# Token mixing, gated decay attention and expert feed-forward block

A Trainium2 kernel in raw Bass, and a series of changes to it. Each change is traced through the code, then its result is given.

The kernel handles 64 sequences in G = 8 groups of 8, with five engine programs ordered against one another only by semaphores. In `turn(it, mix, att)` the engines run token mixing for group `it` if `mix` is set and chunked decay attention for group `it - 1` if `att` is set, so nine turns cover the eight groups. The tensor engine writes the PSUM banks `TB` and `QB`; the vector and scalar engines empty them, and GpSimd does further elementwise work in SBUF. In attention, chunks of 128 positions are scanned into `NC_`, weighted through `ND` and `lam`, and joined in `HR3`. A router then weights eight experts, and the sync engine stores the result.

## The inputs

The reference program's inputs, by name, type and shape:

~~~text
x: float32 [64, 4, 256]
L0_tok_W1: float32 [64, 4]
L0_tok_b1: float32 [64]
L0_tok_W2: float32 [64, 64]
L0_tok_b2: float32 [64]
L0_tok_W3: float32 [64, 4]
L0_tok_b3: float32 [64]
L0_tok_W4: float32 [64, 64]
L0_tok_b4: float32 [64]
L0_attn_Wq: float32 [64, 64]
L0_attn_bq: float32 [64]
L0_attn_Wk: float32 [64, 64]
L0_attn_bk: float32 [64]
L0_attn_Wv: float32 [64, 64]
L0_attn_bv: float32 [64]
L0_attn_Wg: float32 [64, 192]
L0_attn_bg: float32 [192]
L0_attn_input_bias: float32 [64]
L0_attn_norm_scale: float32 [64]
L0_ffn_Wr: float32 [64, 8]
L0_ffn_br: float32 [8]
L0_ffn_W1: float32 [8, 64, 64]
L0_ffn_b1: float32 [8, 64]
L0_ffn_g1: float32 [8, 64]
L0_ffn_be1: float32 [8, 64]
L0_ffn_m1: float32 [8, 64]
L0_ffn_v1: float32 [8, 64]
L0_ffn_W2: float32 [8, 64, 64]
L0_ffn_b2: float32 [8, 64]
L0_ffn_g2: float32 [8, 64]
L0_ffn_be2: float32 [8, 64]
L0_ffn_m2: float32 [8, 64]
L0_ffn_v2: float32 [8, 64]
L0_ffn_Wo: float32 [8, 64, 64]
L0_ffn_bo: float32 [8, 64]
~~~

## The kernel

This version passes the check below. Parts that the changes do not touch are left out, as marked.

~~~python
from contextlib import ExitStack
import concourse.bass as bass
from concourse import mybir
F32 = mybir.dt.float32
ALU = mybir.AluOpType
ACT = mybir.ActivationFunctionType
AX_X = mybir.AxisListType.X
P = 128
D = 64
T = 256
NB = 64
GB = 8
SB = GB // 2
G = NB // GB
PC = SB * T
HC = PC // 2
C = 128
REF = 0.45
E = 8
EP = E // 2
UW = T + 1
FC = 512
NFC = NB // 2 * T // FC
TOK_EPS, RMS_EPS, BN_EPS = 1e-5, 1e-8, 1e-3
ROWS = ["tok_b1", "tok_b2", "tok_b3", "tok_b4", "bq", "bk", "bv", "bgi", "bgf", "bgo", "input_bias", "norm_scale"]
BN_ROWS = ["b1", "g1", "be1", "m1", "v1", "b2", "g2", "be2", "m2", "v2"]
NR = len(BN_ROWS) * EP + len(ROWS)
def build(nc, x, tok_W1, tok_b1, tok_W2, tok_b2, tok_W3, tok_b3, tok_W4, tok_b4, Wq, bq, Wk, bk, Wv, bv,
          Wg, bg, input_bias, norm_scale, Wr, br, W1, b1, g1, be1, m1, v1, W2, b2, g2, be2, m2, v2, Wo, bo, out):
    with ExitStack() as ctx:
        def sb(name, shape):
            return ctx.enter_context(nc.sbuf_tensor(name, shape, F32))
        def sem(name):
            return ctx.enter_context(nc.semaphore(name))
# ... lines 35 to 57 left out
        HH = sb("HH", [P, NB // 2 * T])
# ... lines 59 to 61 left out
        X = sb("X", [4, GB * T])
        A = sb("A", [P, GB * T])
        CT = sb("CT", [P, PC])
        Z = sb("Z", [P, GB * T])
        U = sb("U", [P, GB * UW])
        UF = sb("UF", [P, GB * UW])
        SQ = sb("SQ", [P, PC])
        XC = sb("XC", [P, PC])
        RS_FS = sb("RS_FS", [P, PC])
        LF = sb("LF", [P, PC])
        LI = sb("LI", [P, PC])
        K_NN = sb("K_NN", [P, PC])
        KZ = sb("KZ", [P, 2, PC])
        Q = sb("Q", [P, PC])
        V = sb("V", [P, PC])
        EO = sb("EO", [P, PC])
        M = sb("M", [P, SB * UW])
        IS_HR = sb("IS_HR", [P, PC])
        NC_ = sb("NC_", [P, PC])
        ND = sb("ND", [P, PC])
        UT = sb("UT", [P, PC])
        AT = sb("AT", [P, GB, 3 * C])
        lam = sb("lam", [P, GB])
        zeros = sb("zeros", [P, C])
        ones = sb("ones", [P, 1])
        side = sb("side", [P, 2])
        H1 = [A[:, 0:1024].rearrange("p (s c) -> p s c", s=2), A[:, 1024:2048].rearrange("p (s c) -> p s c", s=2)]
        H2 = [Z[:, 0:1024].rearrange("p (s c) -> p s c", s=2), Z[:, 1024:2048].rearrange("p (s c) -> p s c", s=2)]
        WM = AT[:, 0:4, 0:T]
        BOW = LF[:, 0:T]
# ... lines 92 to 97 left out
        RES = [XC[:, 0:512], XC[:, 512:1024]]
        OUTT = [V[:, 512 * f:512 * f + 512].rearrange("p (s n c) -> p s n c", s=2, n=2) for f in range(2)]
        TB = [ctx.enter_context(nc.psum_tensor(f"TB{j}", [P, 512], F32)) for j in range(4)]
        QB = [ctx.enter_context(nc.psum_tensor(f"QB{j}", [P, 512], F32)) for j in range(4)]
# ... lines 102 to 110 left out
        def hs(h):
            return slice(HC * h, HC * h + HC)
        def tc(j):
            return slice(512 * j, 512 * j + 512)
        def rowsof(ap, c=T):
            return ap.rearrange("p (n c) -> p n c", c=c)
        def hh(a, h):
            return HH[:, bass.ds(a * PC + HC * h, HC)]
        def xn2(a, h):
            return XN2[:, bass.ds(a * PC + HC * h, HC)]
        def col(name):
            i = len(BN_ROWS) * EP + ROWS.index(name)
            return cols[:, i:i + 1]
        def bn_cols(name):
            i = BN_ROWS.index(name) * EP
            return cols[:, i:i + EP]
# ... lines 127 to 158 left out
        N_MIX, N_ATT, N_FFN, N_ROWS, N_BN = 6, 12, 11, 24, 10
        block = ctx.enter_context(nc.Block())
        @block.sync
        def _(sp):
            def load_x(g):
                return sp.dma_start(X[:, :].rearrange("d (b l) -> d b l", l=T),
                                    x[bass.ds(g * GB, GB)].rearrange("b d l -> d b l"))
            load_x(0).then_inc(x_in, 16)
            with nc.allow_non_contiguous_dma(reason="weights of 64 x 4"):
                sp.dma_start(wac[:, 0:D], tok_W1.rearrange("o d -> d o")).then_inc(mix_loaded, 16)
                sp.dma_start(wac[:, D:P], tok_W3.rearrange("o d -> d o")).then_inc(mix_loaded, 16)
            sp.wait_ge(w_cleared, 1)
            for h in range(2):
                sp.dma_start(w2_raw[half[h], D * h:D * h + D], tok_W2).then_inc(mix_loaded, 16)
                sp.dma_start(w4_raw[:, D * h:D * h + D], tok_W4).then_inc(mix_loaded, 16)
            for n, v in (("tok_b1", tok_b1), ("tok_b2", tok_b2), ("tok_b3", tok_b3), ("tok_b4", tok_b4), ("bq", bq),
                         ("bk", bk), ("bv", bv), ("bgi", bg[0:D]), ("bgf", bg[D:2 * D]), ("bgo", bg[2 * D:3 * D]),
                         ("input_bias", input_bias), ("norm_scale", norm_scale)):
                i = len(BN_ROWS) * EP + ROWS.index(n)
                for h in range(2):
                    sp.dma_start(rows[i:i + 1, D * h:D * h + D],
                                 v.rearrange("(a d) -> a d", a=1)).then_inc(rows_loaded, 16)
            with sp.Fori(1, G) as g:
                sp.wait_ge(s["ac_mm"], 4 * g)
                load_x(g).then_inc(x_in, 16)
            ov = out.rearrange("(g s f n) (p r) d -> g s f p n (r d)", g=G, s=2, f=2, n=2, r=2)
            with sp.Fori(0, G) as g:
                for f in range(2):
                    for k in range(2):
                        sp.wait_ge(b["tr_out"], 4 * g + 2 * f + k + 1)
                        sp.dma_start(ov[bass.ds(g, 1), k, f].rearrange("a p n c -> (a p) n c"),
                                     OUTT[f][:, k]).then_inc(b["stored"], 16)
            sp.wait_ge(b["stored"], 16 * 4 * G)
        @block.gpsimd
        def _(pool):
            nc.gpsimd.memset(w2_raw[:, :], 0.0).then_inc(w_cleared, 1)
            nc.gpsimd.memset(ident[:, :], 0.0).then_inc(id_ready, 1)
            pool.wait_ge(id_ready, 1)
            nc.gpsimd.affine_select(out=ident[:, :], in_=ident[:, :], compare_op=ALU.not_equal, fill=1.0, base=0,
                                    pattern=[[-1, P]], channel_multiplier=1).then_inc(id_ready, 1)
            nc.gpsimd.memset(wproj[:, :, :], 0.0).then_inc(w_cleared, 1)
            nc.gpsimd.memset(fw1[:, :, :, :], 0.0).then_inc(w_cleared, 1)
            nc.gpsimd.memset(fw2[:, :, :], 0.0).then_inc(w_cleared, 1)
            nc.gpsimd.memset(U3[:, :, 0:1], 0.0).then_inc(cleared, 1)
            nc.gpsimd.memset(UF[:, :], 0.0).then_inc(cleared, 1)
            nc.gpsimd.memset(M3[:, :, 0:1], 0.0).then_inc(cleared, 1)
            nc.gpsimd.memset(feat[:, :], 0.0).then_inc(cleared, 1)
            nc.gpsimd.memset(zeros[:, :], 0.0).then_inc(cleared, 1)
            nc.gpsimd.memset(ones_row[:, :], 1.0).then_inc(cleared, 1)
            nc.gpsimd.memset(ones[:, :], 1.0).then_inc(cleared, 1)
            nc.gpsimd.memset(causal[:, :], 1.0).then_inc(mask_ready, 1)
            pool.wait_ge(mask_ready, 1)
            for c in (0, 2):
                v = causal[:, C * c:C * c + C]
                nc.gpsimd.affine_select(out=v, in_=v, compare_op=ALU.is_ge, fill=0.0, base=0,
                                        pattern=[[1, C]], channel_multiplier=-1).then_inc(mask_ready, 1)
            pool.wait_ge(w_cleared, 4)
            for i, v in enumerate((b1, g1, be1, m1, v1, b2, g2, be2, m2, v2)):
                pool.dma_start(rows[i * EP:(i + 1) * EP, :],
                               v.rearrange("(p e) h -> p (e h)", e=2)).then_inc(bn_loaded, 16)
            w2v = W2.rearrange("(p two) h k -> two h p k", two=2)
            wov = Wo.rearrange("(p two) h d -> two h p d", two=2)
            for h in range(2):
                pool.dma_start(fw1[half[h], h, :, :].rearrange("d p (e h) -> d (p e) h", e=2),
                               W1.rearrange("e d h -> d e h")).then_inc(ffn_loaded, 16)
                pool.dma_start(fw2[half[h], :, D * h:D * h + D], w2v[h]).then_inc(ffn_loaded, 16)
                pool.dma_start(fwo[half[h], :, :], wov[h]).then_inc(ffn_loaded, 16)
                pool.dma_start(wr[half[h], :], Wr).then_inc(ffn_loaded, 16)
                pool.dma_start(bo_w[:, D * h:D * h + D], bo).then_inc(ffn_loaded, 16)
            pool.dma_start(br_row[:, :], br.rearrange("(a e) -> a e", a=1)).then_inc(ffn_loaded, 16)
            pool.wait_ge(cleared, 7)
            pool.wait_ge(side_ready, 4)
            def attention(a):
                pool.wait_ge(s["k_out"], 2 * a + 2)
                pool.wait_ge(s["at_mm"], GB * a)
                for k in range(2):
                    nc.gpsimd.tensor_tensor(KZ[:, k, :], K_NN[:, :], side[:, k:k + 1].to_broadcast([P, PC]), ALU.mult).then_inc(s["kz_out"], 1)
                pool.wait_ge(s["m_out"], SB * a + SB)
                nc.gpsimd.tensor_tensor(rowsof(LF[:, :]), rowsof(LF[:, :]), M3[:, :, 0:T], ALU.add)\
                    .then_inc(s["t1_out"], 1)
                nc.gpsimd.tensor_tensor(rowsof(LI[:, :]), rowsof(LI[:, :]), M3[:, :, 1:UW], ALU.subtract)\
                    .then_inc(s["lg_out"], 1)
                pool.wait_ge(s["t1_out"], a + 1)
                nc.gpsimd.tensor_tensor(rowsof(LF[:, :]), rowsof(LF[:, :]), M3[:, :, 1:UW], ALU.subtract)\
                    .then_inc(s["lf2_out"], 1)
                pool.wait_ge(s["o_out"], 2 * a + 2)
                nc.gpsimd.tensor_tensor(EO[:, :], EO[:, :], ones[:, :].to_broadcast([P, PC]), ALU.add).then_inc(s["o1_out"], 1)
                pool.wait_ge(s["is_out"], a + 1)
                nc.gpsimd.tensor_tensor(IS_HR[:, :], IS_HR[:, :], K_NN[:, :], ALU.mult).then_inc(s["ik_out"], 1)
                pool.wait_ge(s["nd_out"], a + 1)
                nc.gpsimd.tensor_tensor(LI[:, :], LI[:, :], ND[:, :], ALU.add).then_inc(s["ar_out"], 1)
                for h in range(2):
                    pool.wait_ge(s["eu_out"], a + 1)
                    pool.wait_ge(s["v_out"], 2 * a + h + 1)
                    nc.gpsimd.tensor_tensor(V[:, hs(h)], V[:, hs(h)], LI[:, hs(h)], ALU.mult)\
                        .then_inc(s["u_out"], 1)
                for h in range(2):
                    pool.wait_ge(s["nn_out"], SB * a + 2 * h + 2)
                    nc.gpsimd.tensor_tensor(K_NN[:, hs(h)], K_NN[:, hs(h)], Q[:, hs(h)], ALU.mult)\
                        .then_inc(s["nq_out"], 1)
                for h in range(2):
                    pool.wait_ge(s["rr_out"], 2 * a + h + 1)
                    nc.gpsimd.tensor_tensor(RS_FS[:, hs(h)], IS_HR[:, hs(h)], RS_FS[:, hs(h)], ALU.mult)\
                        .then_inc(s["y_out"], 1)
                for n in range(SB):
                    pool.wait_ge(s["xn2_out"], 2 * a + n // 2 + 1)
                    pool.wait_ge(s["feat_out"], SB * a + n)
                    nc.gpsimd.tensor_tensor(feat[:, :], feat[:, :], XN2[:, bass.ds(a * PC + T * n, T)], ALU.add)\
                        .then_inc(s["feat_out"], 1)
            attention(0)
            with pool.Fori(1, G) as a:
                attention(a)
            pool.wait_ge(b["bo_out"], 1)
            def residual(g):
                for f in range(2):
                    pool.wait_ge(b["res"], 2 * g)
                    nc.gpsimd.tensor_tensor(rowsof(R1[f]), rowsof(hh(g, f)),
                                            BOW.unsqueeze(1).to_broadcast([P, 2, T]), ALU.add).then_inc(b["res_a"], 1)
            residual(0)
            with pool.Fori(1, G) as g:
                residual(g)
        @block.scalar
        def _(act):
            act.wait_ge(w_cleared, 2)
            for i, w in enumerate((Wg[:, D:2 * D], Wg[:, 0:D], Wk, Wq, Wv, Wg[:, 2 * D:3 * D])):
                for h in range(2):
                    act.dma_start(wproj[half[h], i, D * h:D * h + D], w).then_inc(att_loaded, 16)
# ... lines 286 to 288 left out
            act.wait_ge(bn_ln, 2)
            nc.scalar.activation(bn_s[:, :, :], bn_s[:, :, :], ACT.Exp, scale=-0.5).then_inc(bn_rs, 1)
            act.wait_ge(derived, 5)
            def relu(it, k, js):
                for i, j in enumerate(js):
                    act.wait_ge(s["mix_add"], 28 * it + 4 * k + i + 1)
                    nc.scalar.activation(U3[:, 2 * j:2 * j + 2, 1:UW], Z3[:, 2 * j:2 * j + 2, :], ACT.Relu)\
                        .then_inc(s["mix_relu"], 1)
            def turn(it, mix, att):
# ... lines 298 to 355 left out
                if att:
                    act.wait_ge(s["lg_out"], a + 1)
                    nc.scalar.activation(IS_HR[:, :], LI[:, :], ACT.Exp).then_inc(s["is_out"], 1)
                    act.wait_ge(s["lf2_out"], a + 1)
                    nc.scalar.activation(RS_FS[:, :], LF[:, :], ACT.Exp).then_inc(s["fs_out"], 1)
                if mix:
                    relu(it, 4, range(4))
                if att:
                    act.wait_ge(s["ar_out"], a + 1)
                    nc.scalar.activation(LI[:, :], LI[:, :], ACT.Exp).then_inc(s["eu_out"], 1)
                    nc.scalar.activation(ND[:, :], ND[:, :], ACT.Exp, scale=-1.0).then_inc(s["et_out"], 1)
                    act.wait_ge(s["lam_in"], 2 * a + 2)
                    nc.scalar.activation(lam[:, :], lam[:, :], ACT.Exp).then_inc(s["lam_out"], 1)
                if mix:
                    relu(it, 5, range(4))
                if att:
                    for h in range(2):
                        act.wait_ge(s["ut_mm"], 2 * a + h + 1)
                        nc.scalar.activation(UT[:, hs(h)], QB[2 + h][:, :], ACT.Identity).then_inc(s["ut_out"], 1)
# ... lines 375 to 384 left out
                                             ACT.Relu).then_inc(s["uf_out"], 1)
                if att:
                    act.wait_ge(s["lam_out"], a + 1)
                    for n in range(SB):
                        act.wait_ge(s["av_mm"], SB * a + n + 1)
                        nc.scalar.activation(SQ[:, C * n:C * n + C], QB[n][:, C:2 * C], ACT.Identity,
                                             scale=lam[:, 2 * n:2 * n + 1]).then_inc(s["tmp_out"], 1)
                if mix:
                    for h in range(2):
                        act.wait_ge(s["fin_add"], 2 * it + h + 1)
                        nc.scalar.activation(hh(it, h), Z[:, hs(h)], ACT.Relu, bias=c_bias).then_inc(s["h1_out"], 1)
                if att:
                    for h in range(2):
                        act.wait_ge(s["o_h"], 2 * a + h + 1)
                        nc.scalar.activation(SQ[:, hs(h)], IS_HR[:, hs(h)], ACT.Square).then_inc(s["sqo_out"], 1)
                    for h in range(2):
                        act.wait_ge(s["rms_mm"], 2 * a + h + 1)
# ... lines 402 to 407 left out
                    for h in range(2):
                        act.wait_ge(s["l2c_mm"], 2 * a + h + 1)
                        nc.scalar.activation(SQ[:, hs(h)], QB[2 + h][:, :], ACT.Square).then_inc(s["sq2_out"], 1)
                    for h in range(2):
                        act.wait_ge(s["var2_mm"], 2 * a + h + 1)
                        nc.scalar.activation(RS_FS[:, hs(h)], QB[h][:, :], ACT.Ln, bias=TOK_EPS)\
                            .then_inc(s["rs2_ln"], 1)
                    for h in range(2):
                        act.wait_ge(s["rs2_ln"], 2 * a + h + 1)
                        nc.scalar.activation(RS_FS[:, hs(h)], RS_FS[:, hs(h)], ACT.Exp, scale=-0.5)\
                            .then_inc(s["rs2_out"], 1)
            turn(0, True, False)
            turn(1, True, True)
            with act.Fori(2, G) as it:
                turn(it, True, True)
            turn(G, False, True)
            for t in range(2):
                act.wait_ge(b["nmx"], 1)
                nc.scalar.activation(wx[:, t, :], QB[t][:, 0:E], ACT.Exp, bias=wmx[:, t:t + 1],
                                     accum_out=wsm[:, t:t + 1]).then_inc(b["ex"], 1)
            act.wait_ge(bn_ready, 7)
            def h1(g, t):
                for k in range(2):
                    act.wait_ge(b["l1_mm"], 16 * g + 2 * t + k + 1)
                    nc.scalar.activation(H1[t % 2][:, k, :], TB[k][:, :], ACT.Relu, bias=bn_t[:, 0, t % EP:t % EP + 1],
                                         scale=bn_s[:, 0, t % EP:t % EP + 1]).then_inc(b["h1"], 1)
            def h2(g, t):
                for k in range(2):
                    act.wait_ge(b["l2_mm"], 16 * g + 2 * t + k + 1)
                    nc.scalar.activation(H2[t % 2][:, k, :], TB[2 + k][:, :], ACT.Relu,
                                         bias=bn_t[:, 1, t % EP:t % EP + 1],
                                         scale=bn_s[:, 1, t % EP:t % EP + 1]).then_inc(b["h2"], 1)
            def experts(g):
                for t in range(2 * EP + 1):
                    if t < 2 * EP:
                        h1(g, t)
                    if t >= 1:
                        h2(g, t - 1)
            experts(0)
            with act.Fori(1, G) as g:
                experts(g)
        @block.tensor
        def _(pe):
            pe.wait_ge(id_ready, 2)
            pe.wait_ge(mix_loaded, 16 * N_MIX)
            pe.transpose(TB[0][:, 0:P], w2_raw[:, :], ident[:, :]).then_inc(setup_mm, 1)
            pe.transpose(TB[1][:, 0:D], w4_raw[:, :], ident[0:D, 0:D]).then_inc(setup_mm, 1)
            pe.wait_ge(rows_loaded, 16 * N_ROWS)
            pe.wait_ge(bn_loaded, 16 * N_BN)
            pe.transpose(TB[2][:, 0:NR], rows[:, :], ident[0:NR, 0:NR]).then_inc(setup_mm, 1)
            pe.wait_ge(setup_out, 3)
            pe.wait_ge(cleared, 7)
            pe.wait_ge(mats, 9)
            pe.wait_ge(att_loaded, 16 * N_ATT)
            def layer(it, k, js):
                for i, j in enumerate(js):
                    pe.wait_ge(s["mix_relu"], 28 * it + 4 * k + j + 1)
                    if k == 0:
                        pe.wait_ge(s["c_out"], 4 * it + j + 1)
                    pe.matmul(TB[j][:, :], w2T[:, :], U3[:, 2 * j:2 * j + 2, 0:T], start=True, stop=True)\
                        .then_inc(s["mix_mm"], 1)
            def project(a, p):
                freed = ("xc_out", "rs_ln", "f_out", "i_out", "k_out", "q_out")[p]
                for h in range(2):
                    if p == 0:
                        pe.wait_ge(s["xn_out"], 2 * a + h + 1)
                    pe.wait_ge(s[freed], 2 * a + h + 1)
                    pe.matmul(QB[(2 * p + h) % 4][:, :], wproj[:, p, :], XC[:, hs(h)], start=True, stop=True)\
                        .then_inc(s["proj_mm"], 1)
            def scores(a, bs):
                for bb in bs:
                    k, n = bb // SB, bb % SB
                    if bb == 0:
                        pe.wait_ge(s["kz_out"], 2 * a + 2)
                        pe.wait_ge(s["q_out"], 2 * a + 2)
                    if bb < 2:
                        pe.wait_ge(s["v_out"], 2 * a + bb + 1)
                    elif bb < 4:
                        pe.wait_ge(s["o_out"], 2 * a + bb - 1)
                    else:
                        pe.wait_ge(s["at_out"], GB * a + bb - 3)
                    pe.matmul(QB[bb % 4][:, 0:T], KZ[:, k, T * n:T * n + C], Q[:, T * n:T * n + T],
                              start=True, stop=True)
                    pe.matmul(QB[bb % 4][:, T:T + C], KZ[:, k, T * n + C:T * n + T], Q[:, T * n + C:T * n + T],
                              start=True, stop=True).then_inc(s["at_mm"], 1)
            def turn(it, mix, att):
# ... lines 494 to 569 left out
                if att:
                    pe.wait_ge(s["hr_out"], SB * a + SB)
                    for h in range(2):
                        pe.wait_ge(s["sqo_out"], 2 * a + h + 1)
# ... lines 574 to 579 left out
                    for h in range(2):
                        pe.wait_ge(s["sq2_out"], 2 * a + h + 1)
                        pe.wait_ge(s["rr_ln"], 2 * a + h + 1)
                        pe.matmul(QB[h][:, :], mean_mat[:, :], SQ[:, hs(h)], start=True, stop=True)\
                            .then_inc(s["var2_mm"], 1)
            turn(0, True, False)
            turn(1, True, True)
            with pe.Fori(2, G) as it:
                turn(it, True, True)
            turn(G, False, True)
            pe.wait_ge(ffn_loaded, 16 * N_FFN)
            pe.wait_ge(s["feat_out"], SB * G)
            pe.wait_ge(bn_ready, 8)
            pe.wait_ge(s["rs2_ln"], 2 * G)
            for t in range(2):
                pe.matmul(QB[t][:, 0:E], feat[:, P * t:P * t + P], wr[:, :], start=True, stop=False)
                pe.matmul(QB[t][:, 0:E], ones_row[:, :], br_row[:, :], start=False, stop=True)\
                    .then_inc(b["lg_mm"], 1)
            for t in range(2):
# ... lines 599 to 610 left out
            def l1(g, t):
                for k in range(2):
                    pe.wait_ge(b["h1"], 16 * g + 2 * t)
                    pe.matmul(TB[k][:, :], fw1[:, k, t % EP, :], xn2(g, t // EP), start=True, stop=True)\
                        .then_inc(b["l1_mm"], 1)
            def l2(g, t):
                for k in range(2):
                    pe.wait_ge(b["h1"], 16 * g + 2 * t + k + 1)
                    pe.wait_ge(b["h2"], 16 * g + 2 * t)
                    pe.matmul(TB[2 + k][:, :], fw2[:, t % EP, :], H1[t % 2][:, k, :], start=True, stop=True)\
                        .then_inc(b["l2_mm"], 1)
            def l3(g, t):
                f, p = t // EP, t % EP
                pe.wait_ge(b["res"], 2 * g)
                pe.wait_ge(b["hw"], 16 * g + 2 * t + 2)
                for k in range(2):
                    mm = pe.matmul(QB[f][half[k], :], fwo[:, p, :], H2[t % 2][:, k, :],
                                   start=(p == 0), stop=(p == EP - 1))
                if p == EP - 1:
                    mm.then_inc(b["l3_mm"], 1)
            def turn_out(g, f):
                pe.wait_ge(b["res"], 2 * g + f + 1)
                pe.wait_ge(b["tr_out"], 4 * g)
                for n in range(2):
                    for r in range(2):
                        mm = pe.transpose(QB[2 + f][:, P * (2 * n + r):P * (2 * n + r) + P],
                                          RES[f][:, T * n + r:T * n + T:2], ident[:, :])
                mm.then_inc(b["tr_mm"], 1)
            def experts(g):
                for t in range(2 * EP + 2):
                    if t < 2 * EP:
                        l1(g, t)
                    if 1 <= t <= 2 * EP:
                        l2(g, t - 1)
                    if t >= 2:
                        l3(g, t - 2)
                    if t == EP + 3:
                        turn_out(g, 0)
                turn_out(g, 1)
            experts(0)
            with pe.Fori(1, G) as g:
                experts(g)
        @block.vector
        def _(dve):
            for k in range(2):
                for h in range(2):
                    nc.vector.memset(side[half[h], k:k + 1], float(h == k)).then_inc(side_ready, 1)
            for m, v in ((mean_mat, 1.0 / D), (sum_mat, 1.0)):
                for h in range(2):
                    nc.vector.memset(m[half[h], D * h:D * h + D], v).then_inc(mats, 1)
                    nc.vector.memset(m[half[h], D * (1 - h):D * (1 - h) + D], 0.0).then_inc(mats, 1)
            dve.wait_ge(mats, 8)
            dve.wait_ge(id_ready, 2)
            nc.vector.tensor_tensor(center_mat[:, :], ident[:, :], mean_mat[:, :], ALU.subtract).then_inc(mats, 1)
            for i, (dst, src) in enumerate(((w2T[:, :], TB[0][:, 0:P]), (w4T[:, :], TB[1][:, 0:D]),
                                            (cols[:, :], TB[2][:, 0:NR]))):
                dve.wait_ge(setup_mm, i + 1)
                nc.vector.tensor_copy(dst, src).then_inc(setup_out, 1)
            dve.wait_ge(setup_out, 3)
            nc.vector.tensor_scalar(neg_bf, col("bgf"), -1.0, None, ALU.mult).then_inc(derived, 1)
            nc.vector.tensor_scalar(bias_i, col("bgi"), col("input_bias"), 0.2, ALU.add, ALU.mult).then_inc(derived, 1)
            nc.vector.tensor_scalar(neg_bo, col("bgo"), -1.0, None, ALU.mult).then_inc(derived, 1)
            nc.vector.tensor_tensor(a_bias, col("tok_b1"), col("tok_b2"), ALU.add).then_inc(derived, 1)
            nc.vector.scalar_tensor_tensor(out=c_bias, in0=col("tok_b4"), scalar=2.0, in1=col("tok_b3"),
# ... lines 675 to 680 left out
            nc.vector.tensor_tensor(bn_t[:, :, :], bn_t[:, :, :], bn_s[:, :, :], ALU.mult).then_inc(bn_ready, 1)
            dve.wait_ge(bn_ready, 5)
            for i, ben in enumerate(("be1", "be2")):
                nc.vector.tensor_tensor(bn_t[:, i, :], bn_t[:, i, :], bn_cols(ben), ALU.add).then_inc(bn_ready, 1)
            dve.wait_ge(ffn_loaded, 16 * N_FFN)
            nc.vector.tensor_scalar(wr[:, :], wr[:, :], 1.0 / NB, None, ALU.mult).then_inc(bn_ready, 1)
            dve.wait_ge(cleared, 7)
            dve.wait_ge(mask_ready, 3)
            def add(it, k, js):
                for i, j in enumerate(js):
                    dve.wait_ge(s["mix_mm"], 28 * it + 4 * k + i + 1)
                    nc.vector.tensor_tensor(Z[:, tc(j)], TB[j][:, :], A[:, tc(j)], ALU.add).then_inc(s["mix_add"], 1)
            def scores(a, bs):
                for bb in bs:
                    dve.wait_ge(s["at_mm"], GB * a + bb + 1)
                    nc.vector.tensor_tensor(AT[:, bb, :], QB[bb % 4][:, 0:3 * C], causal[:, :], ALU.mult)\
                        .then_inc(s["at_out"], 1)
            def turn(it, mix, att):
                a = it - 1
                if mix:
                    dve.wait_ge(s["fin_add"], 2 * it)
                    for j in range(4):
                        dve.wait_ge(s["ac_mm"], 4 * it + j + 1)
                        nc.vector.tensor_copy(CT[half[j // 2], 512 * (j % 2):512 * (j % 2) + 512], TB[j][half[1], :])\
                            .then_inc(s["c_out"], 1)
                if att:
                    dve.wait_ge(s["xn2_out"], 2 * a)
                    for h in range(2):
                        dve.wait_ge(s["sq_out"], 2 * a + h + 1)
                        nc.vector.tensor_copy(XC[:, hs(h)], QB[h][:, :]).then_inc(s["xc_out"], 1)
                if mix:
                    add(it, 0, range(4))
                if att:
# ... lines 714 to 731 left out
                if att:
                    dve.wait_ge(s["i_out"], 2 * a + 2)
                    nc.vector.tensor_scalar(LI[:, :], LI[:, :], 1.0, None, ALU.add).then_inc(s["li_a"], 1)
                    dve.wait_ge(s["li_a"], a + 1)
                    nc.vector.reciprocal(LI[:, :], LI[:, :]).then_inc(s["li_b"], 1)
# ... lines 737 to 744 left out
                    for n in range(SB):
                        nc.vector.tensor_tensor_scan(M3[:, n, 1:UW], LF[:, T * n:T * n + T], LI[:, T * n:T * n + T],
                                                     0.0, ALU.add, ALU.max).then_inc(s["m_out"], 1)
                if mix:
                    add(it, 3, range(4))
                if att:
                    scores(a, range(0, 4))
                    dve.wait_ge(s["lf2_out"], a + 1)
                    for n in ("nd_out", "ends_out", "g_out"):
                        dve.wait_ge(s[n], a)
                    dve.wait_ge(s["lam_in"], 2 * a)
                    for c in range(GB):
                        nc.vector.tensor_tensor_scan(NC_[:, C * c:C * c + C], LF[:, C * c:C * c + C], zeros[:, :],
                                                     0.0, ALU.add, ALU.min).then_inc(s["nc_out"], 1)
                    dve.wait_ge(s["nc_out"], GB * a + GB)
                    nc.vector.scalar_tensor_tensor(out=ND3, in0=NC3[:, :, C - 1:C].to_broadcast([P, GB, C]), scalar=REF,
                                                   in1=NC3, op0=ALU.mult, op1=ALU.subtract).then_inc(s["nd_out"], 1)
                    nc.vector.tensor_scalar(lam[:, 0:GB:2].unsqueeze(2), NC3[:, 0:GB:2, C - 1:C], 1.0 - REF, None,
                                            ALU.mult).then_inc(s["lam_in"], 1)
                    nc.vector.tensor_scalar(lam[:, 1:GB:2].unsqueeze(2), NC3[:, 1:GB:2, C - 1:C], REF, None,
                                            ALU.mult).then_inc(s["lam_in"], 1)
                    nc.vector.tensor_copy(decay_ends[:, bass.ds(a * GB, GB)].unsqueeze(2), NC3[:, :, C - 1:C])\
                        .then_inc(s["ends_out"], 1)
                if mix:
                    add(it, 4, range(4))
                if att:
                    scores(a, range(4, 8))
# ... lines 772 to 774 left out
                    for n in range(SB):
                        r = slice(T * n, T * n + T)
                        nc.vector.tensor_tensor_scan(K_NN[:, r], RS_FS[:, r], IS_HR[:, r], 0.0, ALU.mult, ALU.add)\
                            .then_inc(s["nn_out"], 1)
                if mix:
                    add(it, 5, range(4))
                if att:
                    dve.wait_ge(s["den_out"], 2 * a + 2)
                    dve.wait_ge(s["o1_out"], a + 1)
                    nc.vector.scalar_tensor_tensor(out=EO[:, :], in0=K_NN[:, :], scalar=1e-6, in1=EO[:, :],
                                                   op0=ALU.max, op1=ALU.mult).then_inc(s["g_a"], 1)
                if mix:
                    add(it, 6, (0, 2, 1, 3))
                if att:
                    dve.wait_ge(s["g_a"], a + 1)
                    nc.vector.reciprocal(EO[:, :], EO[:, :]).then_inc(s["g_b"], 1)
                    dve.wait_ge(s["g_b"], a + 1)
                    dve.wait_ge(s["et_out"], a + 1)
                    nc.vector.tensor_tensor(EO[:, :], EO[:, :], ND[:, :], ALU.mult).then_inc(s["g_out"], 1)
                    dve.wait_ge(s["nn_out"], SB * a + SB)
                    for n in range(SB):
                        dve.wait_ge(s["tmp_out"], SB * a + n + 1)
                        nc.vector.scalar_tensor_tensor(out=HR3[:, n, C:T], in0=SQ[:, C * n:C * n + C],
                                                       scalar=lam[:, 2 * n + 1:2 * n + 2], in1=QB[n][:, T:T + C],
                                                       op0=ALU.mult, op1=ALU.add)\
                            .then_inc(s["hr_a"], 1)
                        nc.vector.tensor_copy(HR3[:, n, 0:C], QB[n][:, 0:C]).then_inc(s["hr_out"], 1)
                    dve.wait_ge(s["g_out"], a + 1)
                    for h in range(2):
                        dve.wait_ge(s["hr_out"], SB * a + 2 * h + 2)
                        dve.wait_ge(s["hr_a"], SB * a + 2 * h + 2)
                        nc.vector.tensor_tensor(IS_HR[:, hs(h)], IS_HR[:, hs(h)], EO[:, hs(h)], ALU.mult)\
                            .then_inc(s["o_h"], 1)
                if mix:
                    for h in range(2):
                        dve.wait_ge(s["fin_mm"], 2 * it + h + 1)
                        nc.vector.tensor_tensor(Z[:, hs(h)], TB[h][:, :], CT[:, hs(h)], ALU.add)\
                            .then_inc(s["fin_add"], 1)
                if att:
                    for h in range(2):
# ... lines 815 to 821 left out
                    for h in range(2):
                        dve.wait_ge(s["xc2_out"], 2 * a + h + 1)
                        dve.wait_ge(s["rs2_out"], 2 * a + h + 1)
                        nc.vector.tensor_tensor(xn2(a, h), XC[:, hs(h)], RS_FS[:, hs(h)], ALU.mult)\
                            .then_inc(s["xn2_out"], 1)
            turn(0, True, False)
            turn(1, True, True)
            with dve.Fori(2, G) as it:
                turn(it, True, True)
            turn(G, False, True)
            for t in range(2):
                dve.wait_ge(b["lg_mm"], t + 1)
                nc.vector.tensor_reduce(wmx[:, t:t + 1], QB[t][:, 0:E], AX_X, ALU.max).then_inc(b["mx"], 1)
            dve.wait_ge(b["mx"], 2)
            nc.vector.tensor_scalar(wmx, wmx, -1.0, None, ALU.mult).then_inc(b["nmx"], 1)
            dve.wait_ge(b["ex"], 2)
            nc.vector.reciprocal(wrc, wsm).then_inc(b["rc"], 1)
# ... lines 839 to 842 left out
            for t in range(2):
                dve.wait_ge(b["wn"], t + 1)
                nc.vector.tensor_copy(wb[:, t, :].rearrange("p (e c) -> p e c", c=D),
                                      wn[:, t, :].unsqueeze(2).to_broadcast([P, E, D])).then_inc(b["wb"], 1)
            dve.wait_ge(b["w_mm"], 1)
            for p in range(EP):
# ... lines 849 to 853 left out
            def weigh(g, t):
                for k in range(2):
                    dve.wait_ge(b["h2"], 16 * g + 2 * t + k + 1)
                    v = rowsof(H2[t % 2][:, k, :])
                    nc.vector.tensor_tensor(v, v, WM[:, t % EP, :].unsqueeze(1).to_broadcast([P, 2, T]), ALU.mult)\
                        .then_inc(b["hw"], 1)
            def finish(g, f):
                dve.wait_ge(b["l3_mm"], 2 * g + f + 1)
                dve.wait_ge(b["res_a"], 2 * g + f + 1)
                dve.wait_ge(b["tr_mm"], 2 * g)
                nc.vector.tensor_tensor(RES[f], QB[f][:, :], R1[f], ALU.add).then_inc(b["res"], 1)
            def token_major(g, f):
                dve.wait_ge(b["tr_mm"], 2 * g + f + 1)
                dve.wait_ge(b["stored"], 64 * g)
                for k in range(2):
                    nc.vector.tensor_copy(OUTT[f][:, k].rearrange("p n (r d) -> p (n r) d", r=2),
                                          QB[2 + f][:, :].rearrange("p (m k d) -> p m k d", k=2, d=D)[:, :, k, :])\
                        .then_inc(b["tr_out"], 1)
            def experts(g):
                for t in range(2 * EP):
                    weigh(g, t)
                    if t == EP:
                        finish(g, 0)
                    if t == EP + 2:
                        token_major(g, 0)
                finish(g, 1)
                token_major(g, 1)
            experts(0)
            with dve.Fori(1, G) as g:
                experts(g)
_INS = ["x", "tok_W1", "tok_b1", "tok_W2", "tok_b2", "tok_W3", "tok_b3", "tok_W4", "tok_b4",
        "attn_Wq", "attn_bq", "attn_Wk", "attn_bk", "attn_Wv", "attn_bv", "attn_Wg", "attn_bg",
        "attn_input_bias", "attn_norm_scale", "ffn_Wr", "ffn_br", "ffn_W1", "ffn_b1", "ffn_g1", "ffn_be1",
        "ffn_m1", "ffn_v1", "ffn_W2", "ffn_b2", "ffn_g2", "ffn_be2", "ffn_m2", "ffn_v2", "ffn_Wo", "ffn_bo"]
def kernel(**inputs):
    import numpy as np
# ... lines 890 to 893 left out
    for name in _INS:
        a = np.ascontiguousarray(inputs[name if name == "x" else "L0_" + name])
        arrays["in_" + name] = a
        args.append(nc.dram_tensor("in_" + name, a.shape, mybir.dt.from_np(a.dtype), kind="ExternalInput").ap())
    result = nc.dram_tensor("result", (NB, T, D), F32, kind="ExternalOutput").ap()
# ... lines 899 to 902 left out
~~~

## The check

Each version is built for the chip and then run in the instruction-level simulator with its race detector on. The run must end, and the outputs must be finite and agree with the reference within bounds. A version can fail by a data race (a PSUM bank conflict among them), a semaphore race, a deadlock, NaN or inf, wrong values, a read of memory that it has not written, or a refusal by the build. The simulator fills memory that was never written with NaN and refuses most reads of bytes that still belong to an earlier tile.

## Change 1, to the kernel above

~~~diff
--- before.py
+++ after.py
@@ -750,9 +750,8 @@
                 if att:
                     scores(a, range(0, 4))
                     dve.wait_ge(s["lf2_out"], a + 1)
-                    for n in ("nd_out", "ends_out", "g_out"):
+                    for n in ("nd_out", "lam_in", "ends_out", "g_out"):
                         dve.wait_ge(s[n], a)
-                    dve.wait_ge(s["lam_in"], 2 * a)
                     for c in range(GB):
                         nc.vector.tensor_tensor_scan(NC_[:, C * c:C * c + C], LF[:, C * c:C * c + C], zeros[:, :],
                                                      0.0, ALU.add, ALU.min).then_inc(s["nc_out"], 1)
~~~

The change folds the separate wait on `lam_in` at `2 * a` into the loop over `nd_out`, `ends_out` and `g_out`, so that it now waits for `a`. Two things are to be checked: whether both `lam` writes of the previous turn have finished reading `NC3` before the scans overwrite `NC_`, and whether both columns sets of `lam` are free of readers when they are rewritten.

`lam_in` rises by two a turn, one for each `tensor_scalar` into `lam`, so the folded wait asks for half of the increments posted before turn `a`. In turn `a - 1` the scalar engine's `act.wait_ge(s["lam_in"], 2 * a + 2)` demands the full `2 * a` before the Exp of `lam`. That Exp posts `lam_out`, which gates the four `SQ` activations, and the vector engine takes `dve.wait_ge(s["tmp_out"], SB * a + n + 1)` for each of the four. The vector engine therefore leaves turn `a - 1` with both `lam` writes complete, and their reads of `NC3` end before the scans write `NC_`.

The even columns of `lam` are read by those four `SQ` activations, so the same `tmp_out` waits retire them. The odd columns are read by the four `scalar_tensor_tensor` instructions into `HR3[:, n, C:T]`, which post `hr_a`. At `h = 1`, `dve.wait_ge(s["hr_a"], SB * a + 2 * h + 2)` collects all four. All eight columns are free of readers when turn `a` rewrites them.

Verdict: it passes the check.

Result: the version passed the check.

## Change 2, on top of change 1

~~~diff
--- before.py
+++ after.py
@@ -15,7 +15,7 @@
 PC = SB * T
 HC = PC // 2
 C = 128
-REF = 0.45
+LAYERS = 8
 E = 8
 EP = E // 2
 UW = T + 1
@@ -81,7 +81,7 @@
         ND = sb("ND", [P, PC])
         UT = sb("UT", [P, PC])
         AT = sb("AT", [P, GB, 3 * C])
-        lam = sb("lam", [P, GB])
+        lam = sb("lam", [P, SB])
         zeros = sb("zeros", [P, C])
         ones = sb("ones", [P, 1])
         side = sb("side", [P, 2])
@@ -364,8 +364,8 @@
                     act.wait_ge(s["ar_out"], a + 1)
                     nc.scalar.activation(LI[:, :], LI[:, :], ACT.Exp).then_inc(s["eu_out"], 1)
                     nc.scalar.activation(ND[:, :], ND[:, :], ACT.Exp, scale=-1.0).then_inc(s["et_out"], 1)
-                    act.wait_ge(s["lam_in"], 2 * a + 2)
-                    nc.scalar.activation(lam[:, :], lam[:, :], ACT.Exp).then_inc(s["lam_out"], 1)
+                    act.wait_ge(s["lam_in"], a + 1)
+                    nc.scalar.activation(lam[:, :], lam[:, :], ACT.Exp, scale=0.5).then_inc(s["lam_out"], 1)
                 if mix:
                     relu(it, 5, range(4))
                 if att:
@@ -388,7 +388,7 @@
                     for n in range(SB):
                         act.wait_ge(s["av_mm"], SB * a + n + 1)
                         nc.scalar.activation(SQ[:, C * n:C * n + C], QB[n][:, C:2 * C], ACT.Identity,
-                                             scale=lam[:, 2 * n:2 * n + 1]).then_inc(s["tmp_out"], 1)
+                                             scale=lam[:, n:n + 1]).then_inc(s["tmp_out"], 1)
                 if mix:
                     for h in range(2):
                         act.wait_ge(s["fin_add"], 2 * it + h + 1)
@@ -756,12 +756,10 @@
                         nc.vector.tensor_tensor_scan(NC_[:, C * c:C * c + C], LF[:, C * c:C * c + C], zeros[:, :],
                                                      0.0, ALU.add, ALU.min).then_inc(s["nc_out"], 1)
                     dve.wait_ge(s["nc_out"], GB * a + GB)
-                    nc.vector.scalar_tensor_tensor(out=ND3, in0=NC3[:, :, C - 1:C].to_broadcast([P, GB, C]), scalar=REF,
+                    nc.vector.scalar_tensor_tensor(out=ND3, in0=NC3[:, :, C - 1:C].to_broadcast([P, GB, C]), scalar=0.5,
                                                    in1=NC3, op0=ALU.mult, op1=ALU.subtract).then_inc(s["nd_out"], 1)
-                    nc.vector.tensor_scalar(lam[:, 0:GB:2].unsqueeze(2), NC3[:, 0:GB:2, C - 1:C], 1.0 - REF, None,
-                                            ALU.mult).then_inc(s["lam_in"], 1)
-                    nc.vector.tensor_scalar(lam[:, 1:GB:2].unsqueeze(2), NC3[:, 1:GB:2, C - 1:C], REF, None,
-                                            ALU.mult).then_inc(s["lam_in"], 1)
+                    nc.vector.tensor_tensor(lam[:, :].unsqueeze(2), NC3[:, 0:GB:2, C - 1:C], NC3[:, 1:GB:2, C - 1:C],
+                                            ALU.add).then_inc(s["lam_in"], 1)
                     nc.vector.tensor_copy(decay_ends[:, bass.ds(a * GB, GB)].unsqueeze(2), NC3[:, :, C - 1:C])\
                         .then_inc(s["ends_out"], 1)
                 if mix:
@@ -793,9 +791,7 @@
                     dve.wait_ge(s["nn_out"], SB * a + SB)
                     for n in range(SB):
                         dve.wait_ge(s["tmp_out"], SB * a + n + 1)
-                        nc.vector.scalar_tensor_tensor(out=HR3[:, n, C:T], in0=SQ[:, C * n:C * n + C],
-                                                       scalar=lam[:, 2 * n + 1:2 * n + 2], in1=QB[n][:, T:T + C],
-                                                       op0=ALU.mult, op1=ALU.add)\
+                        nc.vector.tensor_tensor(HR3[:, n, C:T], SQ[:, C * n:C * n + C], QB[n][:, T:T + C], ALU.add)\
                             .then_inc(s["hr_a"], 1)
                         nc.vector.tensor_copy(HR3[:, n, 0:C], QB[n][:, 0:C]).then_inc(s["hr_out"], 1)
                     dve.wait_ge(s["g_out"], a + 1)
~~~

The change moves the decay reference from `REF` to 0.5, keeps one `lam` column per sequence, and applies the whole factor in the `SQ` activation. Two things are to be checked: whether the exponential of half the summed `NC3` ends equals the product of the two former factors, and whether every wait on `lam_in` matches one increment a turn.

With a reference r, `ND3` holds r·end − NC for each chunk. Key positions take exp of `LI` plus `ND`, through `V`, and query positions take exp of `ND` with `scale=-1.0`, through `EO`. Inside one chunk r cancels. From chunk `2n` to chunk `2n + 1`, with ends e0 and e1, the weights still lack exp((1 − r)·e0 + r·e1). The version it starts from supplies this in two factors, in `SQ` and in `HR3`. Now r is 0.5 in `ND3` too, so the missing factor is exp(0.5·(e0 + e1)): `ALU.add` of the strides `0:GB:2` and `1:GB:2`, then Exp with `scale=0.5`. Each stride has four entries, filling `lam` of width SB = 4, and `lam[:, n:n + 1]` belongs to sequence `n`. `HR3` then needs only `SQ` plus `QB[n][:, T:T + C]`, so the factor is applied once.

One `tensor_tensor` a turn now posts `lam_in`. The scalar engine waits for `a + 1`, which is that turn's increment, and the vector loop waits for `a`, which is the total of the turns before. Each wait equals a posted count.

Verdict: it passes the check.

Result: the version passed the check.

## Change 3, on top of change 2

~~~diff
--- before.py
+++ after.py
@@ -265,18 +265,14 @@
                     pool.wait_ge(s["feat_out"], SB * a + n)
                     nc.gpsimd.tensor_tensor(feat[:, :], feat[:, :], XN2[:, bass.ds(a * PC + T * n, T)], ALU.add)\
                         .then_inc(s["feat_out"], 1)
-            attention(0)
-            with pool.Fori(1, G) as a:
+            with pool.Fori(0, G) as a:
                 attention(a)
             pool.wait_ge(b["bo_out"], 1)
-            def residual(g):
+            with pool.Fori(0, G) as g:
                 for f in range(2):
                     pool.wait_ge(b["res"], 2 * g)
                     nc.gpsimd.tensor_tensor(rowsof(R1[f]), rowsof(hh(g, f)),
                                             BOW.unsqueeze(1).to_broadcast([P, 2, T]), ALU.add).then_inc(b["res_a"], 1)
-            residual(0)
-            with pool.Fori(1, G) as g:
-                residual(g)
         @block.scalar
         def _(act):
             act.wait_ge(w_cleared, 2)
@@ -417,8 +413,7 @@
                         nc.scalar.activation(RS_FS[:, hs(h)], RS_FS[:, hs(h)], ACT.Exp, scale=-0.5)\
                             .then_inc(s["rs2_out"], 1)
             turn(0, True, False)
-            turn(1, True, True)
-            with act.Fori(2, G) as it:
+            with act.Fori(1, G) as it:
                 turn(it, True, True)
             turn(G, False, True)
             for t in range(2):
@@ -437,15 +432,12 @@
                     nc.scalar.activation(H2[t % 2][:, k, :], TB[2 + k][:, :], ACT.Relu,
                                          bias=bn_t[:, 1, t % EP:t % EP + 1],
                                          scale=bn_s[:, 1, t % EP:t % EP + 1]).then_inc(b["h2"], 1)
-            def experts(g):
+            with act.Fori(0, G) as g:
                 for t in range(2 * EP + 1):
                     if t < 2 * EP:
                         h1(g, t)
                     if t >= 1:
                         h2(g, t - 1)
-            experts(0)
-            with act.Fori(1, G) as g:
-                experts(g)
         @block.tensor
         def _(pe):
             pe.wait_ge(id_ready, 2)
@@ -583,8 +575,7 @@
                         pe.matmul(QB[h][:, :], mean_mat[:, :], SQ[:, hs(h)], start=True, stop=True)\
                             .then_inc(s["var2_mm"], 1)
             turn(0, True, False)
-            turn(1, True, True)
-            with pe.Fori(2, G) as it:
+            with pe.Fori(1, G) as it:
                 turn(it, True, True)
             turn(G, False, True)
             pe.wait_ge(ffn_loaded, 16 * N_FFN)
@@ -636,7 +627,7 @@
                         mm = pe.transpose(QB[2 + f][:, P * (2 * n + r):P * (2 * n + r) + P],
                                           RES[f][:, T * n + r:T * n + T:2], ident[:, :])
                 mm.then_inc(b["tr_mm"], 1)
-            def experts(g):
+            with pe.Fori(0, G) as g:
                 for t in range(2 * EP + 2):
                     if t < 2 * EP:
                         l1(g, t)
@@ -647,9 +638,6 @@
                     if t == EP + 3:
                         turn_out(g, 0)
                 turn_out(g, 1)
-            experts(0)
-            with pe.Fori(1, G) as g:
-                experts(g)
         @block.vector
         def _(dve):
             for k in range(2):
@@ -698,13 +686,11 @@
             def turn(it, mix, att):
                 a = it - 1
                 if mix:
-                    dve.wait_ge(s["fin_add"], 2 * it)
                     for j in range(4):
                         dve.wait_ge(s["ac_mm"], 4 * it + j + 1)
                         nc.vector.tensor_copy(CT[half[j // 2], 512 * (j % 2):512 * (j % 2) + 512], TB[j][half[1], :])\
                             .then_inc(s["c_out"], 1)
                 if att:
-                    dve.wait_ge(s["xn2_out"], 2 * a)
                     for h in range(2):
                         dve.wait_ge(s["sq_out"], 2 * a + h + 1)
                         nc.vector.tensor_copy(XC[:, hs(h)], QB[h][:, :]).then_inc(s["xc_out"], 1)
@@ -750,8 +736,6 @@
                 if att:
                     scores(a, range(0, 4))
                     dve.wait_ge(s["lf2_out"], a + 1)
-                    for n in ("nd_out", "lam_in", "ends_out", "g_out"):
-                        dve.wait_ge(s[n], a)
                     for c in range(GB):
                         nc.vector.tensor_tensor_scan(NC_[:, C * c:C * c + C], LF[:, C * c:C * c + C], zeros[:, :],
                                                      0.0, ALU.add, ALU.min).then_inc(s["nc_out"], 1)
@@ -788,7 +772,6 @@
                     dve.wait_ge(s["g_b"], a + 1)
                     dve.wait_ge(s["et_out"], a + 1)
                     nc.vector.tensor_tensor(EO[:, :], EO[:, :], ND[:, :], ALU.mult).then_inc(s["g_out"], 1)
-                    dve.wait_ge(s["nn_out"], SB * a + SB)
                     for n in range(SB):
                         dve.wait_ge(s["tmp_out"], SB * a + n + 1)
                         nc.vector.tensor_tensor(HR3[:, n, C:T], SQ[:, C * n:C * n + C], QB[n][:, T:T + C], ALU.add)\
@@ -820,8 +803,7 @@
                         nc.vector.tensor_tensor(xn2(a, h), XC[:, hs(h)], RS_FS[:, hs(h)], ALU.mult)\
                             .then_inc(s["xn2_out"], 1)
             turn(0, True, False)
-            turn(1, True, True)
-            with dve.Fori(2, G) as it:
+            with dve.Fori(1, G) as it:
                 turn(it, True, True)
             turn(G, False, True)
             for t in range(2):
@@ -864,7 +846,7 @@
                     nc.vector.tensor_copy(OUTT[f][:, k].rearrange("p n (r d) -> p (n r) d", r=2),
                                           QB[2 + f][:, :].rearrange("p (m k d) -> p m k d", k=2, d=D)[:, :, k, :])\
                         .then_inc(b["tr_out"], 1)
-            def experts(g):
+            with dve.Fori(0, G) as g:
                 for t in range(2 * EP):
                     weigh(g, t)
                     if t == EP:
@@ -873,9 +855,6 @@
                         token_major(g, 0)
                 finish(g, 1)
                 token_major(g, 1)
-            experts(0)
-            with dve.Fori(1, G) as g:
-                experts(g)
 _INS = ["x", "tok_W1", "tok_b1", "tok_W2", "tok_b2", "tok_W3", "tok_b3", "tok_W4", "tok_b4",
         "attn_Wq", "attn_bq", "attn_Wk", "attn_bk", "attn_Wv", "attn_bv", "attn_Wg", "attn_bg",
         "attn_input_bias", "attn_norm_scale", "ffn_Wr", "ffn_br", "ffn_W1", "ffn_b1", "ffn_g1", "ffn_be1",
~~~

The change folds the peeled first iterations into the loops and removes vector-engine waits on `fin_add`, `xn2_out`, `nd_out`, `lam_in`, `ends_out`, `g_out` and `nn_out`. Two things are to be checked: whether the reads of `XC` counted by `xn2_out` end before the next turn's copies overwrite it, and whether the copy into `decay_ends` has read `NC3` before the scans rewrite `NC_`.

A turn ends with `nc.vector.tensor_tensor(xn2(a, h), XC[:, hs(h)], RS_FS[:, hs(h)], ALU.mult)`, which reads `XC` and posts `xn2_out`. The next mixing turn issues four `CT` copies behind `ac_mm`, waits for `sq_out`, and runs `nc.vector.tensor_copy(XC[:, hs(h)], QB[h][:, :])`. Those two waits are all the vector engine meets on this stretch, and neither counts the product. The scalar engine's last post of the earlier turn, `rs2_out`, comes before the product, which waits for it. The deleted `dve.wait_ge(s["xn2_out"], 2 * a)` named that completion, so the overwrite of `XC` has no semaphore behind the read. The Trainium skill's PSUM page calls VectorE's queue strict FIFO, but that order alone does not show the read complete, and the race detector asks for a semaphore that does.

The copy into `decay_ends` reads `NC3` ahead of the instruction that posts `g_a`. In the same turn `dve.wait_ge(s["g_a"], a + 1)` holds the engine until that later instruction completes, and with it the copy. `NC_` is therefore safe; the race is on `XC`.

Verdict: it fails with a data race.

Result: the version failed with a data race.

~~~text
RaceCondition: Single-core race (core 0)
WRITE(XC) without proper synchronization with prior op READ(XC) which is DVE instruction #154, but this WRITE is only synchronized with DVE instructions through #153.
Prior Instruction I-2077 : DVE TensorTensor out=[dt.float32@XN2_set:R[DVE_tmp_2078][[8192, 128], [1, 512]]] in=[dt.float32@XC_set:[[1024, 128], [1, 512]], dt.float32@RS_FS_set:[[1024, 128], [1, 512]]] op=AluOpType.mult  update:S[xn2_out]++1
Current Instruction I-1793 : DVE TensorCopy wait:S[sq_out]>=R[DVE_tmp_1790] out=[dt.float32@XC_set:[[1024, 128], [1, 512]]] in=[dt.float32@QB0_set:[[512, 128], [1, 512]]]  update:S[xc_out]++1
~~~

## Change 4, to the kernel above

~~~diff
--- before.py
+++ after.py
@@ -388,7 +388,7 @@
                     for n in range(SB):
                         act.wait_ge(s["av_mm"], SB * a + n + 1)
                         nc.scalar.activation(SQ[:, C * n:C * n + C], QB[n][:, C:2 * C], ACT.Identity,
-                                             scale=lam[:, 2 * n:2 * n + 1]).then_inc(s["tmp_out"], 1)
+                                             scale=lam[:, n:n + 1]).then_inc(s["tmp_out"], 1)
                 if mix:
                     for h in range(2):
                         act.wait_ge(s["fin_add"], 2 * it + h + 1)
~~~

The change makes the scalar engine's scaling of `QB[n]` into `SQ` take column `n` of `lam` in place of column `2 * n`. Two things are to be checked: whether column `n` holds the `1.0 - REF` factor of sequence `n` for all four values, and whether its product with `lam[:, 2 * n + 1:2 * n + 2]` in `HR3` is that sequence's decay.

`lam` has GB = 8 columns, one for each chunk of 128. The first `tensor_scalar` writes columns `0:GB:2` with `1.0 - REF` times the chunk's end, and the second writes `1:GB:2` with `REF` times the end. Sequence `n` spans chunks `2n` and `2n + 1`, so its `1.0 - REF` factor lies in column `2n`. The new `scale=lam[:, n:n + 1]` takes columns 0, 1, 2 and 3. Column 0 is right for sequence 0. Sequence 1 takes column 1, the `REF` factor of sequence 0; sequence 2 takes column 2, which belongs to sequence 1; sequence 3 takes column 3, the `REF` factor of sequence 1.

`HR3[:, n, C:T]` multiplies `SQ` by `lam[:, 2 * n + 1:2 * n + 2]`. For sequence 1, with e1, e2, e3 the ends of chunks 1, 2 and 3, the product becomes exp(0.45·e1 + 0.45·e3) where exp(0.55·e2 + 0.45·e3) is due. Sequences 2 and 3 are wrong in the same manner. The Exp covers every column before `lam_out`, so ordering is intact; the second chunk of three sequences in four is mis-scaled.

Verdict: it gives wrong values.

Result: the version gave wrong values.

~~~text
output 0 (64, 256, 64): relative error 1.155e-01 (under 2e-2 is asked for); farthest at (9, 129, 33): -7.067979335784912 for 0.02659982442855835
~~~

## Change 5, on top of change 2

~~~diff
--- before.py
+++ after.py
@@ -788,7 +788,6 @@
                     dve.wait_ge(s["g_b"], a + 1)
                     dve.wait_ge(s["et_out"], a + 1)
                     nc.vector.tensor_tensor(EO[:, :], EO[:, :], ND[:, :], ALU.mult).then_inc(s["g_out"], 1)
-                    dve.wait_ge(s["nn_out"], SB * a + SB)
                     for n in range(SB):
                         dve.wait_ge(s["tmp_out"], SB * a + n + 1)
                         nc.vector.tensor_tensor(HR3[:, n, C:T], SQ[:, C * n:C * n + C], QB[n][:, T:T + C], ALU.add)\
@@ -820,8 +819,7 @@
                         nc.vector.tensor_tensor(xn2(a, h), XC[:, hs(h)], RS_FS[:, hs(h)], ALU.mult)\
                             .then_inc(s["xn2_out"], 1)
             turn(0, True, False)
-            turn(1, True, True)
-            with dve.Fori(2, G) as it:
+            with dve.Fori(1, G) as it:
                 turn(it, True, True)
             turn(G, False, True)
             for t in range(2):
~~~

The change removes the vector engine's wait on `nn_out` ahead of the `HR3` writes and folds its `turn(1, True, True)` into the loop. Two things are to be checked: whether the scans into `K_NN` have finished reading `IS_HR` before `HR3` is written, and whether the loop body's wait counts and slices are right at `it` equal to 1.

Each turn's four scans into `K_NN[:, r]` read `IS_HR[:, r]` and post `nn_out`. Behind them in the vector queue stands the `scalar_tensor_tensor` into `EO`, which posts `g_a`. Before the reciprocal the engine executes `dve.wait_ge(s["g_a"], a + 1)`, then waits for `g_b`, and only afterwards reaches the `HR3` writes. The Trainium skill's PSUM page states that VectorE's queue is strict FIFO and that an engine-attached increment fires on completion. A `g_a` count of `a + 1` thus shows that the four scans ahead of it have ended, and the removed wait for `SB * a + SB` asked for nothing further.

`dve.Fori(1, G)` makes seven trips, `it` = 1 to 7, in place of one peeled call and six trips; with `turn(0, True, False)` and `turn(G, False, True)` there are still nine turns. At `it` = 1, `a` is 0. The waits at `2 * a` on `xn2_out` and at `a` on `nd_out`, `lam_in`, `ends_out` and `g_out` ask for 0, and `fin_add` asks for 2, which turn 0 posts. `ac_mm` asks for 5 to 8, `decay_ends` starts at 0, and `xn2(a, h)` starts at 0 and 512. These are the peeled call's numbers.

Verdict: it passes the check.

Result: the version passed the check.

## Change 6, on top of change 2

~~~diff
--- before.py
+++ after.py
@@ -750,8 +750,6 @@
                 if att:
                     scores(a, range(0, 4))
                     dve.wait_ge(s["lf2_out"], a + 1)
-                    for n in ("nd_out", "lam_in", "ends_out", "g_out"):
-                        dve.wait_ge(s[n], a)
                     for c in range(GB):
                         nc.vector.tensor_tensor_scan(NC_[:, C * c:C * c + C], LF[:, C * c:C * c + C], zeros[:, :],
                                                      0.0, ALU.add, ALU.min).then_inc(s["nc_out"], 1)
@@ -788,7 +786,6 @@
                     dve.wait_ge(s["g_b"], a + 1)
                     dve.wait_ge(s["et_out"], a + 1)
                     nc.vector.tensor_tensor(EO[:, :], EO[:, :], ND[:, :], ALU.mult).then_inc(s["g_out"], 1)
-                    dve.wait_ge(s["nn_out"], SB * a + SB)
                     for n in range(SB):
                         dve.wait_ge(s["tmp_out"], SB * a + n + 1)
                         nc.vector.tensor_tensor(HR3[:, n, C:T], SQ[:, C * n:C * n + C], QB[n][:, T:T + C], ALU.add)\
~~~

The change removes the vector engine's waits on `nd_out`, `lam_in`, `ends_out` and `g_out` before the `NC_` scans, and on `nn_out` before the `HR3` writes. Two things are to be checked: whether the previous turn's reads of `NC3`, the copy into `decay_ends` included, are complete before `NC_` is overwritten, and whether the `K_NN` scans have finished reading `IS_HR` before `HR3` is written.

Three vector instructions of turn `a - 1` read `NC3`: the `scalar_tensor_tensor` into `ND3`, the `tensor_tensor` into `lam` and the copy into `decay_ends`. All three are queued ahead of the instruction that posts `g_a`, and `dve.wait_ge(s["g_a"], a + 1)` in that turn holds the engine until it completes. VectorE's queue is strict FIFO, so the three reads end with it, well before the next scans write `NC_`. The other counts are also met. `nd_out` passes through GpSimd's `ar_out` to the scalar engine's `et_out`; `lam_in` passes through `lam_out` to `tmp_out`; the vector engine waits for both ends. It waits for `g_out` itself, at `a + 1`, before multiplying `IS_HR` by `EO`.

The four `K_NN` scans read `IS_HR` and stand ahead of the same `g_a` instruction of their own turn. The engine passes the waits on `g_a` and `g_b` before its first `HR3` write, so the four scans have completed by then. The removed `nn_out` wait at `SB * a + SB` guarded an order that `g_a` already gives.

Verdict: it passes the check.

Result: the version passed the check.

## Change 7, on top of change 2

~~~diff
--- before.py
+++ after.py
@@ -202,6 +202,7 @@
             nc.gpsimd.memset(U3[:, :, 0:1], 0.0).then_inc(cleared, 1)
             nc.gpsimd.memset(UF[:, :], 0.0).then_inc(cleared, 1)
             nc.gpsimd.memset(M3[:, :, 0:1], 0.0).then_inc(cleared, 1)
+            nc.gpsimd.memset(KZ[:, :, :], 0.0).then_inc(cleared, 1)
             nc.gpsimd.memset(feat[:, :], 0.0).then_inc(cleared, 1)
             nc.gpsimd.memset(zeros[:, :], 0.0).then_inc(cleared, 1)
             nc.gpsimd.memset(ones_row[:, :], 1.0).then_inc(cleared, 1)
@@ -226,8 +227,7 @@
                 pool.dma_start(wr[half[h], :], Wr).then_inc(ffn_loaded, 16)
                 pool.dma_start(bo_w[:, D * h:D * h + D], bo).then_inc(ffn_loaded, 16)
             pool.dma_start(br_row[:, :], br.rearrange("(a e) -> a e", a=1)).then_inc(ffn_loaded, 16)
-            pool.wait_ge(cleared, 7)
-            pool.wait_ge(side_ready, 4)
+            pool.wait_ge(cleared, 8)
             def attention(a):
                 pool.wait_ge(s["k_out"], 2 * a + 2)
                 pool.wait_ge(s["at_mm"], GB * a)
~~~

The change adds a memset of `KZ` that increments `cleared`, raises the GpSimd wait on `cleared` to 8 and removes its wait on `side_ready`. Two things are to be checked: whether the memsets of `side` are ordered before `attention` reads it, and whether the waits for `cleared` at 7 on the tensor and vector engines cover every cleared buffer those engines read.

The four memsets of `side` head the vector block; the eight `mats` memsets follow, then `dve.wait_ge(mats, 8)` and `center_mat`, which posts the ninth. VectorE's queue is strict FIFO, so `mats` at 9 means `side` is written. The tensor engine passes `pe.wait_ge(mats, 9)` before any projection. In `project`, `freed` names `k_out` at `p` = 4, whose banks `QB[0]` and `QB[1]` were last filled at `p` = 2 with `Wk`, so `k_out` marks that product read out. `attention` waits for `k_out` at `2 * a + 2` before it multiplies by `side`, which is thus ordered behind the memsets.

`cleared` now gets eight posts, in the order `U3`, `UF`, `M3`, `KZ`, `feat`, `zeros`, `ones_row`, `ones`. The Trainium skill's GPSIMD page has an instruction complete only when all eight cores are done, and each core works in order, so a count of 7 covers everything up to `ones_row`. The tensor engine's `U3`, `UF`, `KZ`, `feat` and `ones_row` and the vector engine's `zeros` are among those seven. `ones` feeds GpSimd's own add into `EO`, behind `pool.wait_ge(cleared, 8)`, which also precedes every `KZ` product.

Verdict: it passes the check.

Result: the version passed the check.
